# A change to a kernel

A Trainium2 kernel in raw Bass. Each change is traced through the code before it is run; then its result is given, and at the end why.

## The inputs

From the reference program:

~~~python
kernel_name = 'mk_decoder_preln_d1_seqx_r8_e332f2'
~~~

The reference program's inputs, by name, type and shape:

~~~text
x: float32 [64, 128, 128]
ctx_768: float32 [64, 77, 96]
L0_attn_attention_mask: int32 [8, 512]
L0_attn_Wq: float32 [128, 128]
L0_attn_bq: float32 [128]
L0_attn_Wk: float32 [128, 128]
L0_attn_bk: float32 [128]
L0_attn_Wv: float32 [128, 128]
L0_attn_bv: float32 [128]
L0_attn_Wd: float32 [128, 128]
L0_attn_bd: float32 [128]
L0_attn_gamma: float32 [128]
L0_attn_beta: float32 [128]
L0_xattn_Wq: float32 [128, 128]
L0_xattn_bq: float32 [128]
L0_xattn_Wk: float32 [96, 128]
L0_xattn_bk: float32 [128]
L0_xattn_Wv: float32 [96, 128]
L0_xattn_bv: float32 [128]
L0_xattn_Wo: float32 [128, 128]
L0_xattn_bo: float32 [128]
L0_ffn_router_w: float32 [8, 128]
L0_ffn_w1: float32 [8, 128, 512]
L0_ffn_w2: float32 [8, 512, 128]
~~~

## The kernel

This version passes the check below. Parts that the changes do not touch are left out, as marked.

~~~python
from contextlib import ExitStack
import concourse.bass as bass
from concourse import mybir
F32 = mybir.dt.float32
I32 = mybir.dt.int32
U32 = mybir.dt.uint32
ALU = mybir.AluOpType
ACT = mybir.ActivationFunctionType
AX = mybir.AxisListType
ds = bass.ds
P = 128
NB = 64
T = 4
NG = NB // T
NH, HD = 16, 8
HG = 4
NK, CK = 77, 96
# ... lines 18 to 27 stand in the diff
SCALE = HD ** -0.5
EPS = 1e-5
EPS_ATTN, EPS_ATTN_LN = 1e-6, 1e-12
V_BQ, V_BK, V_BV, V_BD, V_GAMMA, V_BETA, V_BQ2, V_BK2, V_BV2, V_BO2 = range(10)
NV = 10
W_Q, W_K, W_V, W_D, W_Q2, W_O2 = range(6)
USES = [("xnT", "L"), ("aoT", "R"), ("xn2T", "M"), ("q", "L"), ("x2", "R"), ("kp0", "L"), ("kp1", "L"),
        ("pv0", "X"), ("kv0", "L"), ("kv1", "L"), ("pvT0", "X"), ("nd0", "L"), ("nd1", "L"),
        ("cT", "L"), ("pv1", "X"), ("hs", "L"), ("pvT1", "X"), ("xn3T", "R"), ("pv2", "X"),
        ("k2T", "M"), ("pvT2", "X"), ("logits", "R"), ("q2T", "M"), ("pv3", "X"), ("v2", "M"), ("pvT3", "X")]
LAG = {"N": -1, "L": 0, "M": 1, "X": 2, "R": 3, "W": 4, "V": 5}
def runs(stage, i):
    return not isinstance(i, int) or 0 <= i - LAG[stage] < NG
def use_of(name, i):
    at = [n for n, _ in USES].index(name)
    bank = at % 2
    mine = [s for n, s in USES[bank::2]]
    if isinstance(i, int):
        before = sum(min(max(i - LAG[s], 0), NG) for s in mine)
    else:
        before = i * len(mine) - sum(LAG[s] for s in mine)
    return bank, before + sum(1 for n, s in USES[bank:at:2] if runs(s, i))
def decoder_layer(nc, x, ctxT, wA, wC, wr, w1, w2, vrow, vcol, out, expert_rows, y_rows):
    with ExitStack() as ctx:
        def sb(name, shape, dt=F32):
            return ctx.enter_context(nc.sbuf_tensor(name, shape, dt))
        def sem(name):
            return ctx.enter_context(nc.semaphore(name))
# ... lines 56 to 58 left out
        w1_s = sb("w1_s", [P, E * F])
        w2_s = sb("w2_s", [P, E * FC * P])
        vb = sb("vb", [P, NV, P])
        vc = sb("vc", [P, NV])
        ident = sb("ident", [P, P])
        ones = sb("ones", [P, P])
        before = sb("before", [P, P])
        bmask = sb("bmask", [P, P])
        hmask = sb("hmask", [P, HG])
        hmask16 = sb("hmask16", [P, NH])
        expo = sb("expo", [P, T])
        bq2s = sb("bq2s", [P, 1])
        bv2c = sb("bv2c", [P, P])
        bo_all = sb("bo_all", [P, P])
        tok_i = sb("tok_i", [P, NB], I32)
        e_i = sb("e_i", [P, 3, 2, E], I32)
        e_f = sb("e_f", [P, 3, 2, E])
# ... lines 76 to 89 stand in the diff
        qT = sb("qT", [P, T * P])
        kvb = sb("kvb", [P, T, 2 * P + 1])
        ek = sb("ek", [P, T, P])
        rk = sb("rk", [P, T, P])
        kk = sb("kk", [P, T, P])
        kvm = sb("kvm", [P, T, P + NH])
# ... lines 96 to 108 stand in the diff
        xn2 = sb("xn2", [P, T, P])
        xn2T = sb("xn2T", [P, T * P])
        cg = sb("cg", [CK, T * NK])
        q2 = sb("q2", [P, T * P])
        k2 = sb("k2", [P, T * NK])
        v2 = sb("v2", [NK, T, NH, 64])
        pvs = sb("pvs", [P, 2, 2 * P])
        kblk = sb("kblk", [P, T, HG, NK])
# ... lines 117 to 127 left out
        row = sb("row", [P, T, ROW])
# ... lines 129 to 145 left out
        slot = sb("slot", [P, T * 2], U32)
        cnt = sb("cnt", [P, 2 * E])
        cnt_i = sb("cnt_i", [P, 2 * E], I32)
        nt = sb("nt", [P, 2 * E])
        tail_f = sb("tail_f", [P, 2 * E])
        tail_i = sb("tail_i", [P, 2 * E], I32)
        ends = sb("ends", [P, 2, E])
        past = sb("past", [P, 2, 2, E])
        psum_ = sb("psum_", [P, 2, 2])
        rowf = sb("rowf", [P, 2])
# ... lines 156 to 168 stand in the diff
        S = ctx.enter_context(nc.psum_tensor("S", [P, HG, 512], F32))
        PT = [ctx.enter_context(nc.psum_tensor(f"PT{m}", [P, 512], F32)) for m in range(2)]
        ranks = S[:, HG - 1, HG * NK:HG * NK + 2 * T * 2 * E]
        weights_in, ffn_in, x_in, ctx_in = sem("weights_in"), sem("ffn_in"), sem("x_in"), sem("ctx_in")
        consts, zeroed, hmask_ready = sem("consts"), sem("zeroed"), sem("hmask_ready")
        vcopied, bo_filled, bo_ready = sem("vcopied"), sem("bo_filled"), sem("bo_ready")
        cleared = sem("cleared")
        filled = [sem(f"filled{m}") for m in range(2)]
        freed = [sem(f"freed{m}") for m in range(2)]
        stats, moments, rs_part, rs_ready = sem("stats"), sem("moments"), sem("rs_part"), sem("rs_ready")
        xn_ready, xb_ready, xbeta_ready = sem("xn_ready"), sem("xb_ready"), sem("xbeta_ready")
        eq_ready, qT_ready = sem("eq_ready"), sem("qT_ready")
        ek_ready, rk_ready, kk_ready = sem("ek_ready"), sem("rk_ready"), sem("kk_ready")
        kvm_ready, rdn_ready = sem("kvm_ready"), sem("rdn_ready")
        hstats, hmoments, hrs_part, hrs_ready = sem("hstats"), sem("hmoments"), sem("hrs_part"), sem("hrs_ready")
        hn_ready, hg_part, hg_ready, x1_ready, x1_kept = (sem("hn_ready"), sem("hg_part"), sem("hg_ready"),
                                                          sem("x1_ready"), sem("x1_kept"))
        stats2, moments2, rs2_part, rs2_ready = sem("stats2"), sem("moments2"), sem("rs2_part"), sem("rs2_ready")
        xn2_ready = sem("xn2_ready")
        kblk_ready, scored = sem("kblk_ready"), sem("scored")
        m_raw, m_clipped, z_ready, z_clipped, p_ready = (sem("m_raw"), sem("m_clipped"), sem("z_ready"),
                                                         sem("z_clipped"), sem("p_ready"))
        pt_filled, pt_freed, rd_ready = sem("pt_filled"), sem("pt_freed"), sem("rd_ready")
        stats3, moments3, rs3_part, rs3_ready = sem("stats3"), sem("moments3"), sem("rs3_part"), sem("rs3_ready")
        xn3_ready, chosen, placed, eg_ready, sent = (sem("xn3_ready"), sem("chosen"), sem("placed"),
                                                     sem("eg_ready"), sem("sent"))
# ... lines 195 to 203 stand in the diff
        CLEARS = 2 * NB * P // (P * 8) + 1
        block = ctx.enter_context(nc.Block())
        CHOOSE, PLACE = 12, 16
        def bc(ap, axis, n):
            ap = ap.unsqueeze(axis)
            shape = list(ap.shape)
            shape[axis] = n
            return ap.broadcast_to(shape)
        def group(t, g):
            return t[:, ds(g * T, T), :] if not isinstance(g, int) else t[:, g * T:(g + 1) * T, :]
        def wait_apart(eng, sem, count):
            if not isinstance(count, int):
                count = eng.to_reg(count)
            eng.wait_ge(consts, 5)
            eng.wait_ge(sem, count)
        def iterations(eng, body):
            for i in range(LAG["V"] + 1):
                body(i)
            with eng.Fori(LAG["V"] + 1, NG - 1) as i:
                body(i)
            for i in range(NG - 1, NG + LAG["V"]):
                body(i)
        def write_tails(sp):
# ... lines 227 to 363 stand in the diff
                ins.then_inc(table_steps, 1)
                done[0] += 1
                dve.wait_ge(table_steps, done[0])
# ... lines 367 to 374 stand in the diff
                                            ALU.mult, ALU.add))
# ... lines 376 to 382 stand in the diff
            step(dve.tensor_scalar(none[:], psum_[:, 0], float(E), float(EMPTY), ALU.is_ge, ALU.mult))
            step(dve.tensor_tensor(tab[:, 0:2], rowf[:], none[:], ALU.max))
            step(dve.tensor_scalar(tab[:, 0:2], tab[:, 0:2], float(EMPTY), None, ALU.min))
            step(dve.tensor_scalar(tab[:, 2:4], psum_[:, 0], float(E - 1), None, ALU.min))
            dve.tensor_copy(tab[:, 4:8], tab[:, 0:4]).then_inc(tab_ready, 1)
            dve.wait_ge(tabT_filled, 1)
# ... lines 389 to 395 stand in the diff
                g = r * 2 + u
                for k in range(2):
                    src = (y_rows[k][g * T * P:(g + 1) * T * P] if isinstance(g, int)
                           else y_rows[k][ds(g * (T * P), T * P)])
                    sp.dma_start(yb[:, u, k], src.rearrange("(b s) h -> s b h", s=P)).then_inc(y_in[u], 16)
            halves(sp, body)
        def halves(eng, body):
            for u in range(2):
                body(0, u)
            with eng.Fori(1, NG // 2) as r:
                for u in range(2):
                    body(r, u)
        def combine(dve):
            def body(r, u):
                dve.wait_ge(y_in[u], (r + 1) * 32)
                if not (isinstance(r, int) and r == 0):
                    dve.wait_ge(out_stored[u], r * 16)
                dve.tensor_tensor(ob[:, u], yb[:, u, 0], yb[:, u, 1], ALU.add).then_inc(y_added[u], 1)
                dve.wait_ge(y_added[u], r + 1)
                dve.tensor_tensor(ob[:, u], ob[:, u], group(xs, r * 2 + u), ALU.add).then_inc(out_ready[u], 1)
            halves(dve, body)
        def store_out(act):
            def body(r, u):
                g = r * 2 + u
                act.wait_ge(out_ready[u], r + 1)
                dst = out[g * T:(g + 1) * T] if isinstance(g, int) else out[ds(g * T, T)]
                act.dma_start(dst.rearrange("b s h -> s b h"), ob[:, u]).then_inc(out_stored[u], 16)
            halves(act, body)
# ... lines 424 to 426 left out
        def _(pe):
            pe.wait_ge(vcopied, 2)
            pe.matmul(PT[0][:, 0:P], bv2c[:], wA_s[:, W_O2], start=True, stop=True).then_inc(bo_filled, 1)
            pe.wait_ge(consts, 5)
            pe.wait_ge(bo_ready, 1)
            def begin(name, i):
                m, u = use_of(name, i)
                if not (isinstance(u, int) and u == 0):
                    pe.wait_ge(freed[m], u)
                return bank[m], filled[m]
            def scores(g, b, quadrants=range(HG)):
                n = g * T + b
                pe.wait_ge(kblk_ready, n + 1)
                for q in quadrants:
                    if not (isinstance(n, int) and n == 0):
                        pe.wait_ge(z_ready, n * 4 - 3 + q)
                    ins = pe.matmul(S[:, q, 0:HG * NK], q2[32 * q:32 * q + 32, b * P:(b + 1) * P],
                                    kblk[32 * q:32 * q + 32, b].rearrange("p h k -> p (h k)"),
                                    start=True, stop=True)
                    if q % 2:
                        ins.then_inc(scored, 1)
            def transposes(g, b, c):
                n = g * T + b
                if not (isinstance(n, int) and n == 0 and c < 2):
                    pe.wait_ge(pt_freed, n * 4 + c - 1)
                for h in range(HG):
                    at = (c * HG + h) * NK
                    ins = pe.transpose(PT[c % 2][0:NK, h * P:(h + 1) * P], z[:, b % 2, at:at + NK], ident[:])
                ins.then_inc(pt_filled, 1)
# ... lines 456 to 459 left out
            def by_values(g, b, i):
                n = g * T + b
                pv, done = begin(f"pv{b}", i)
                for q in range(HG):
                    pe.wait_ge(pt_freed, n * 4 + q + 1)
                    at = slice(64 * (q % 2), 64 * (q % 2) + 64)
                    for j in range(HG):
                        h = q * HG + j
                        ins = pe.matmul(pv[at, (q // 2) * P:(q // 2 + 1) * P], v2[:, b, h, :],
# ... lines 469 to 471 left out
                ins.then_inc(done, 1)
            def output_T(g, b, i):
# ... lines 474 to 476 left out
                for half in range(2):
                    ins = pe.transpose(dst[:, half * P:(half + 1) * P], pvs[:, b % 2, half * P:(half + 1) * P],
                                       ident[:])
                ins.then_inc(done, 1)
            def each_tile(name, i, lhsT, rhs, width=P, tiles=range(T)):
                dst, done = begin(name, i)
                for n, b in enumerate(tiles):
                    ins = pe.matmul(dst[:, n * width:(n + 1) * width], lhsT(b), rhs(b), start=True, stop=True)
                ins.then_inc(done, 1)
            def transpose_tiles(name, i, src):
                dst, done = begin(name, i)
                for b in range(T):
                    ins = pe.transpose(dst[:, b * P:(b + 1) * P], src(b), ident[:])
                ins.then_inc(done, 1)
            def part(ap):
                return lambda b: ap[:, b * P:(b + 1) * P]
            def body(i):
# ... lines 494 to 550 left out
                    each_tile("hs", i, part(cT), lambda b: wA_s[:, W_D])
# ... lines 552 to 579 left out
                if M:
                    dst, done = begin("v2", i)
                    for b in range(T):
                        ins = pe.matmul(dst[0:NK, b * P:(b + 1) * P], cg[:, b * NK:(b + 1) * NK], wC_s[:, 1],
                                        start=True, stop=True)
                    ins.then_inc(done, 1)
                if R:
                    pe.wait_ge(chosen, (gr + 1) * CHOOSE)
                    pe.wait_ge(z_ready, (gx * T + T) * 4 if X else NB * 4)
                    if not (isinstance(gr, int) and gr == 0):
# ... lines 590 to 603 left out
            iterations(pe, body)
            pe.wait_ge(tab_ready, 1)
            pe.transpose(bank[0][0:4, 0:P], tab[:, 4:8], ident[:]).then_inc(tabT_filled, 1)
            ffn_tensor(pe)
        @block.sync
        def _(sp):
            sp.dma_start(vb[:], vrow.unsqueeze(0).broadcast_to([P, NV, P])).then_inc(weights_in, 16)
            sp.dma_start(vc[:], vcol).then_inc(weights_in, 16)
            sp.dma_start(wA_s[:], wA).then_inc(weights_in, 16)
            sp.dma_start(wC_s[:], wC).then_inc(weights_in, 16)
            sp.dma_start(wr_s[:], wr).then_inc(weights_in, 16)
            def load_x(g):
                if not (isinstance(g, int) and g == 0):
                    sp.wait_ge(x_in, g * 16)
                src = x[ds(g * T, T)] if not isinstance(g, int) else x[g * T:(g + 1) * T]
                sp.dma_start(group(xs, g), src.rearrange("b s h -> s b h")).then_inc(x_in, 16)
            def load_ctx(g):
                c = T * NK
                if not (isinstance(g, int) and g == 0):
                    b, n = use_of("v2", g - 1 + LAG["M"])
                    sp.wait_ge(filled[b], n + 1)
                src = ctxT[:, ds(g * c, c)] if not isinstance(g, int) else ctxT[:, g * c:(g + 1) * c]
                sp.dma_start(cg[:], src).then_inc(ctx_in, 16)
# ... lines 627 to 629 left out
            sp.dma_start(w1_s[:], w1).then_inc(ffn_in, 16)
            sp.dma_start(w2_s[:], w2).then_inc(ffn_in, 16)
# ... lines 632 to 635 left out
            with sp.Fori(3, NG - 1) as g:
# ... lines 637 to 639 left out
            write_tails(sp)
            ffn_load(sp)
            load_y(sp)
        @block.scalar
        def _(act):
            act.wait_ge(zeroed, 2)
            for rows in y_rows:
# ... lines 647 to 653 stand in the diff
            act.activation(bv2c[:], ones[:], ACT.Copy, scale=vc[:, V_BV2:V_BV2 + 1]).then_inc(vcopied, 1)
            act.wait_ge(vcopied, 2)
            def empty(dst, name, i, cols=512, rows=P, **kw):
                b, n = use_of(name, i)
                act.wait_ge(filled[b], n + 1)
                if kw:
                    act.activation(dst, bank[b][0:rows, 0:cols], ACT.Identity, **kw).then_inc(freed[b], 1)
                else:
                    act.copy(dst, bank[b][0:rows, 0:cols]).then_inc(freed[b], 1)
# ... lines 663 to 666 left out
            def weights_T(g, b, quadrants):
                n = g * T + b
                for c in quadrants:
                    act.wait_ge(pt_filled, n * 4 + c + 1)
                    act.copy(pT[:, b % 2, c * 512:(c + 1) * 512], PT[c % 2][0:NK, :]).then_inc(pt_freed, 1)
            def products(b, i):
                empty(pvs[:, b % 2, :], f"pv{b}", i, cols=2 * P)
            def body(i):
# ... lines 675 to 682 left out
                if L:
                    b, n = use_of("q", i)
                    act.wait_ge(filled[b], n + 1)
                    act.activation(eq[:], bank[b][:], ACT.Exp, bias=vc[:, V_BQ:V_BQ + 1]).then_inc(eq_ready, 1)
                    act.activation(rq[:], bank[b][:], ACT.Relu, bias=vc[:, V_BQ:V_BQ + 1]).then_inc(freed[b], 1)
# ... lines 688 to 700 left out
                if W:
                    if not (isinstance(gw, int) and gw == 0):
                        act.wait_ge(sent, gw * (T * 2 * 16))
                    act.copy(row[:, :, 0:P], xn3[:]).then_inc(row_filled, 1)
# ... lines 705 to 729 left out
                if M:
                    m, u = use_of("v2", i)
                    act.wait_ge(filled[m], u + 1)
                    heads = bank[m][0:NK, :].rearrange("k (g j d) -> k g j d", j=HG, d=HD)
                    into = v2[:].rearrange("k b (q j) c -> k (b q) j c", j=HG)
                    for j in range(HG):
                        ins = act.copy(into[:, :, j, j * HD:(j + 1) * HD], heads[:, :, j, :])
                    ins.then_inc(freed[m], 1)
# ... lines 738 to 740 left out
            iterations(act, body)
            ffn_scalar(act)
            store_out(act)
        @block.gpsimd
        def _(pool):
# ... lines 746 to 748 left out
            pool.memset(tail[:], 0.0)
            pool.memset(carry[:], 0.0)
            pool.memset(ident[:], 0.0)
            pool.memset(before[:], 1.0)
            pool.memset(bmask[:], 1.0)
            pool.iota(tok_i[:], pattern=[[P, NB]], base=0, channel_multiplier=1)
            pool.iota(e_i[:, 0], pattern=[[E * REG, 2], [REG, E]], base=-1, channel_multiplier=0)
            pool.iota(e_i[:, 1], pattern=[[0, 2], [-1, E]], base=E, channel_multiplier=0)
            pool.iota(e_i[:, 2], pattern=[[0, 2], [1, E]], base=0, channel_multiplier=0)
            pool.iota(j_i[:], pattern=[[0, 1]], base=0, channel_multiplier=1)
            pool.memset(kvb[:], 1.0)
            pool.memset(v2[:], 0.0).then_inc(zeroed, 1)
# ... lines 761 to 767 stand in the diff
            pool.affine_select(out=before[:], in_=before[:], compare_op=ALU.is_ge, fill=0.0, base=0,
                               pattern=[[1, P]], channel_multiplier=-1)
            heads = bmask[:].rearrange("p (h d) -> p h d", d=HD)
            pool.affine_select(out=heads, in_=heads, compare_op=ALU.is_ge, fill=0.0, base=0,
                               pattern=[[-HD, NH], [0, HD]], channel_multiplier=1).then_inc(consts, 1)
            pool.wait_ge(consts, 2)
            pool.affine_select(out=heads, in_=heads, compare_op=ALU.is_ge, fill=0.0, base=HD - 1,
                               pattern=[[HD, NH], [0, HD]], channel_multiplier=-1).then_inc(consts, 1)
            pool.tensor_copy(e_f[:], e_i[:]).then_inc(consts, 1)
            pool.tensor_copy(j_f[:], j_i[:]).then_inc(consts, 1)
            def inverse_root(dst, variance, eps, moments, part, ready, g):
                wait_apart(pool, moments, g * T + T)
                pool.tensor_scalar(dst[:], variance, eps, None, ALU.add).then_inc(part, 1)
# ... lines 781 to 785 left out
            def body(i):
                N, L, M, R, V = (runs(stage, i) for stage in "NLMRV")
                gm, gr, gv = (i - LAG[stage] for stage in "MRV")
                if V:
                    pool.wait_ge(row_filled, gv + 1)
                    wait_apart(pool, placed, (gv + 1) * PLACE)
                    for b in range(T):
                        for k in range(2):
                            pool.indirect_dma_start(
                                out=expert_rows, out_offset=bass.IndirectOffsetOnAxis(
                                    ap=slot[:, b * 2 + k:b * 2 + k + 1], axis=0),
                                in_=row[:, b, :], in_offset=None,
                                bounds_check=EMPTY - 1, oob_is_err=False).then_inc(sent, 16)
                if L:
                    pool.wait_ge(xn_ready, i * T + T)
                    pool.tensor_tensor(xb[:], xn[:], bc(vb[:, V_BD], 1, T), ALU.add).then_inc(xb_ready, 1)
                    pool.tensor_tensor(xbeta[:], group(xs, i), bc(vb[:, V_BETA], 1, T), ALU.add)\
                        .then_inc(xbeta_ready, 1)
                if R:
                    inverse_root(rs3, mv3[:, :, 1], EPS, moments3, rs3_part, rs3_ready, gr)
                if L:
                    inverse_root(hrs, hmv[:, :, 1], EPS_ATTN_LN, hmoments, hrs_part, hrs_ready, i)
                    pool.wait_ge(hn_ready, i * T + T)
                    pool.tensor_tensor(hg[:], hn[:], bc(vb[:, V_GAMMA], 1, T), ALU.mult).then_inc(hg_ready, 1)
                if M:
                    m, u = use_of("k2T", i)
                    pool.wait_ge(freed[m], u + 1)
                    for b in range(T):
                        pool.tensor_tensor(kblk[:, b], bc(k2[:, b * NK:(b + 1) * NK], 1, HG),
                                           bc(hmask[:], 2, NK), ALU.mult).then_inc(kblk_ready, 1)
                if L:
                    inverse_root(rs2, mv2[:, :, 1], EPS, moments2, rs2_part, rs2_ready, i)
                if N:
                    inverse_root(rs, mv[:, :, 1], EPS, moments, rs_part, rs_ready, i + 1)
                if L:
                    wait_apart(pool, x1_ready, i + 1)
                    pool.tensor_tensor(group(xs, i), x1[:], bc(bo_all[:], 1, T), ALU.add).then_inc(x1_kept, 1)
            inverse_root(rs, mv[:, :, 1], EPS, moments, rs_part, rs_ready, 0)
            iterations(pool, body)
            ffn_scatter(pool)
        @block.vector
        def _(dve):
            dve.wait_ge(consts, 5)
            dve.tensor_reduce(hmask[:], bmask[:].rearrange("p (q j d) -> p j q d", q=HG, d=HD)[:, :, :, 0],
                              AX.X, ALU.add).then_inc(hmask_ready, 1)
# ... lines 831 to 833 left out
            dve.tensor_tensor(bo_all[:], PT[0][:, 0:P], vb[:, V_BO2], ALU.add).then_inc(bo_ready, 1)
            def moments_of(src, st, mv, sem_stats, sem_moments, g):
                for b in range(T):
                    dve.bn_stats(st[:, b, :], src(b)).then_inc(sem_stats, 1)
# ... lines 838 to 840 left out
            def normal(dst, src, mv, rs, rs_ready, ready, g):
                dve.wait_ge(rs_ready, g + 1)
                for b in range(T):
                    dve.tensor_scalar(dst(b), src(b), mv[:, b, 0:1], rs[:, b:b + 1], ALU.subtract, ALU.mult)\
# ... lines 845 to 848 left out
            def softmax_shift(g, b):
                n = g * T + b
                for half in range(2):
# ... lines 852 to 862 left out
                    for q in range(2):
                        c = (2 * half + q) * HG * NK
                        dve.scalar_tensor_tensor(
# ... lines 866 to 868 left out
                            op0=ALU.max, op1=ALU.subtract).then_inc(z_ready, 1)
                dve.wait_ge(z_ready, n * 4 + 4)
                dve.tensor_scalar(z[:, b % 2, :], z[:, b % 2, :], 0.0, None, ALU.min).then_inc(z_clipped, 1)
            def softmax_divide(g, b, i):
# ... lines 873 to 878 left out
                dve.tensor_tensor(ao[:, b, :].rearrange("p (q j d) -> p q j d", j=HG, d=HD),
                                  pv[:, :, 0:32].rearrange("p q (j d) -> p q j d", d=HD),
                                  bc(rd[:], 3, HD), ALU.mult).then_inc(freed[m], 1)
            def choose(g, i):
                done = [0]
                def step(ins):
                    ins.then_inc(chosen, 1)
                    done[0] += 1
# ... lines 887 to 890 left out
                dve.tensor_copy(lg[:], bank[m][:, 0:T * E].rearrange("p (b e) -> p b e", e=E)).then_inc(freed[m], 1)
                dve.wait_ge(freed[m], u + 1)
                src = lg
                for k in range(2):
# ... lines 895 to 904 left out
                    if k == 0:
# ... lines 906 to 909 left out
                        src = low
                step(dve.tensor_tensor(gap[:], top[:, 1, :], top[:, 0, :], ALU.subtract))
                assert done[0] == CHOOSE
            def place(g):
                done = [0]
                def step(ins):
                    ins.then_inc(placed, 1)
                    done[0] += 1
# ... lines 918 to 951 left out
            def body(i):
# ... lines 953 to 956 left out
                if R:
# ... lines 958 to 960 left out
                    dve.tensor_tensor(group(xs, gr), bank[m][:].rearrange("p (b h) -> p b h", b=T),
                                      group(xs, gr), ALU.add).then_inc(freed[m], 1)
                if L:
                    for half in range(2):
                        m, u = use_of(f"kp{half}", i)
                        dve.wait_ge(filled[m], u + 1)
                        dve.tensor_tensor(kvb[:, 2 * half:2 * half + 2, 0:2 * P],
                                          bank[m][:].rearrange("p (b h) -> p b h", b=2),
                                          bc(vb[:, V_BK:V_BV + 1].rearrange("p a h -> p (a h)"), 1, 2),
                                          ALU.add).then_inc(freed[m], 1)
# ... lines 971 to 1010 left out
                if L:
                    m, u = use_of("hs", i)
                    dve.wait_ge(filled[m], u + 1)
                    dve.wait_ge(xb_ready, i + 1)
                    dve.tensor_tensor(hs[:], bank[m][:].rearrange("p (b h) -> p b h", b=T), xb[:], ALU.add)\
                       .then_inc(freed[m], 1)
                    wait_apart(dve, freed[m], u + 1)
                    moments_of(lambda b: hs[:, b, :], hst, hmv, hstats, hmoments, i)
# ... lines 1019 to 1022 left out
                if L:
                    normal(lambda b: hn[:, b, :], lambda b: hs[:, b, :], hmv, hrs, hrs_ready, hn_ready, i)
# ... lines 1025 to 1028 left out
                if L:
                    dve.wait_ge(hg_ready, i + 1)
                    dve.wait_ge(xbeta_ready, i + 1)
                    dve.tensor_tensor(x1[:], hg[:], xbeta[:], ALU.add).then_inc(x1_ready, 1)
                    wait_apart(dve, x1_ready, i + 1)
                    moments_of(lambda b: x1[:, b, :], st2, mv2, stats2, moments2, i)
# ... lines 1035 to 1037 left out
                if L:
                    normal(lambda b: xn2[:, b, :], lambda b: x1[:, b, :], mv2, rs2, rs2_ready, xn2_ready, i)
# ... lines 1040 to 1046 left out
            def attention_divide(i, half):
                m, u = use_of(f"nd{half}", i)
                pair = slice(2 * half, 2 * half + 2)
                got = bank[m][:, 0:2 * (P + NH)].rearrange("p (b h) -> p b h", b=2)
# ... lines 1051 to 1053 left out
                dve.tensor_tensor(cx[:, pair, :].rearrange("p b (h d) -> p b h d", d=HD),
                                  got[:, :, 0:P].rearrange("p b (h d) -> p b h d", d=HD),
                                  bc(rdn[:, pair, :], 3, HD), ALU.mult).then_inc(freed[m], 1)
# ... lines 1057 to 1059 left out
            iterations(dve, body)
            make_tables(dve)
            ffn_vector(dve)
            combine(dve)
def kernel(**inputs):
# ... lines 1065 to 1071 left out
    arrays = {
        "x": a["x"],
        "ctxT": a["ctx_768"].reshape(NB * NK, CK).T,
        "wA": np.stack([a[A + "Wq"].T, a[A + "Wk"].T, a[A + "Wv"].T, a[A + "Wd"].T, a[C + "Wq"], a[C + "Wo"]], axis=1),
        "wC": np.stack([a[C + "Wk"], a[C + "Wv"]], axis=1),
        "wr": a[M + "router_w"].T,
        "w1": a[M + "w1"].transpose(1, 0, 2).reshape(P, E * F),
        "w2": a[M + "w2"].reshape(E, FC, P, P).transpose(2, 0, 1, 3).reshape(P, E * FC * P),
        "vrow": np.stack(vectors),
        "vcol": np.stack(vectors, axis=1),
    }
    arrays = {k: np.ascontiguousarray(v) for k, v in arrays.items()}
# ... lines 1084 to 1090 stand in the diff
    return r.results[0]["out"]
~~~

## The check

Each version is built for the chip and then run in the instruction-level simulator with its race detector on. The run must end, and the outputs must be finite and agree with the reference within bounds. A version can fail by a data race, a semaphore race, a deadlock, NaN or inf, wrong values, a read of memory that it has not written, or a refusal by the build. The simulator fills memory that was never written with NaN and refuses most reads of bytes that still belong to an earlier tile.

## Change 1, to the kernel above

~~~diff
--- before.py
+++ after.py
@@ -18,10 +18,12 @@
 E, F = 8, 512
 FC = F // P
 CAP = max(1, int(1.25 * NB * P / E * 2))
-REG = CAP + P
+B = 2
+BLK = B * P
+REG = CAP + BLK
 NREG = 2 * E
 EMPTY = NREG * REG
-NTILE = NB + E
+NBLK = NB // B + E
 ROW = P + 3
 BIG = float(1 << 20)
 CLAMP = 10000.0
@@ -76,14 +78,14 @@
         j_i = sb("j_i", [P, 1], I32)
         j_f = sb("j_f", [P, 1])
         zeros = sb("zeros", [P, 1024])
-        tail = sb("tail", [P, ROW])
+        tail = sb("tail", [P, B, ROW])
         xs = sb("xs", [P, NB, P])
         st = sb("st", [P, T, 6])
         mv = sb("mv", [P, T, 2])
         rs = sb("rs", [P, T])
         xn = sb("xn", [P, T, P])
-        xb = sb("xb", [P, T, P])
-        xbeta = sb("xbeta", [P, T, P])
+        xb_xbeta = sb("xb_xbeta", [P, 2 * T, P])
+        xb, xbeta = xb_xbeta[:, 0:T], xb_xbeta[:, T:2 * T]
         xnT = sb("xnT", [P, T * P])
         eq = sb("eq", [P, T * P])
         rq = sb("rq", [P, T * P])
@@ -96,13 +98,13 @@
         rdn = sb("rdn", [P, T, NH])
         cx = sb("cx", [P, T, P])
         cT = sb("cT", [P, T * P])
-        hs = sb("hs", [P, T, P])
+        hs_hn = sb("hs_hn", [P, 2 * T, P])
+        hs, hn = hs_hn[:, 0:T], hs_hn[:, T:2 * T]
         hst = sb("hst", [P, T, 6])
         hmv = sb("hmv", [P, T, 2])
         hrs = sb("hrs", [P, T])
-        hn = sb("hn", [P, T, P])
-        hg = sb("hg", [P, T, P])
-        x1 = sb("x1", [P, T, P])
+        x1_hg = sb("x1_hg", [P, 2 * T, P])
+        x1, hg = x1_hg[:, 0:T], x1_hg[:, T:2 * T]
         st2 = sb("st2", [P, T, 6])
         mv2 = sb("mv2", [P, T, 2])
         rs2 = sb("rs2", [P, T])
@@ -156,13 +158,15 @@
         none = sb("none", [P, 2])
         tab = sb("tab", [P, 8])
         tab_i = sb("tab_i", [4, P], I32)
-        xt = sb("xt", [P, 4, ROW])
-        meta = sb("meta", [P, 4, 3])
-        xtT = sb("xtT", [P, 2, P])
-        hid = sb("hid", [P, 2, F])
-        hT = sb("hT", [P, 2, F])
-        ys = sb("ys", [P, 4, P])
-        yt = sb("yt", [P, 4, 1], U32)
+        xt = sb("xt", [P, 4, B, ROW])
+        meta = sb("meta", [P, 4, B, 3])
+        xtT = sb("xtT", [P, 2, BLK])
+        hT = z[:, :, 0:FC * BLK]
+        w1_e = hs_hn[:].rearrange("p (s a) h -> p s (a h)", s=2)
+        w2_e = xb_xbeta[:].rearrange("p (s a) h -> p s (a h)", s=2)
+        ys = x1_hg[:].rearrange("p (s a) h -> p s a h", a=B)
+        yT = eq[:].rearrange("p (s c) -> p s c", s=2)
+        yt = sb("yt", [P, 4, B], U32)
         yb = w1_s[:, 0:4 * T * P].rearrange("p (s k b h) -> p s k b h", s=2, k=2, b=T)
         ob = w1_s[:, 4 * T * P:6 * T * P].rearrange("p (s b h) -> p s b h", s=2, b=T)
         bank = [ctx.enter_context(nc.psum_tensor(f"bank{m}", [P, 512], F32)) for m in range(2)]
@@ -195,9 +199,10 @@
         ranked, ranks_read, row_filled = sem("ranked"), sem("ranks_read"), sem("row_filled")
         table_steps, tails_known, tails_in = sem("table_steps"), sem("tails_known"), sem("tails_in")
         tab_ready, tabT_filled, tables_ready = sem("tab_ready"), sem("tabT_filled"), sem("tables_ready")
-        xt_in, xt_used, meta_ready, xtT_ready, h_filled, hid_ready, hT_filled, hT_ready, y_filled, ys_ready, \
+        w1_ready, w2_ready = ([sem(f"{name}{m}") for m in range(4)] for name in ("w1_ready", "w2_ready"))
+        xt_in, xt_used, meta_ready, xtT_ready, h_filled, hT_ready, yT_filled, yT_ready, y_filled, ys_ready, \
             y_sent = ([sem(f"{name}{m}") for m in range(4)] for name in (
-                "xt_in", "xt_used", "meta_ready", "xtT_ready", "h_filled", "hid_ready", "hT_filled", "hT_ready",
+                "xt_in", "xt_used", "meta_ready", "xtT_ready", "h_filled", "hT_ready", "yT_filled", "yT_ready",
                 "y_filled", "ys_ready", "y_sent"))
         y_in, y_added, out_ready, out_stored = ([sem(f"{name}{m}") for m in range(2)] for name in (
             "y_in", "y_added", "out_ready", "out_stored"))
@@ -227,137 +232,155 @@
             sp.wait_ge(tails_known, 1)
             sp.wait_ge(sent, NG * T * 2 * 16)
             for r in range(NREG):
-                at = sp.value_load(tail_i[0:1, r:r + 1], min_val=0, max_val=EMPTY - P)
-                sp.dma_start(expert_rows[ds(at, P), :], tail[:]).then_inc(tails_in, 16)
+                at = sp.value_load(tail_i[0:1, r:r + 1], min_val=0, max_val=EMPTY - BLK)
+                sp.dma_start(expert_rows[ds(at, BLK), :].rearrange("(p a) r -> p a r", a=B), tail[:]).then_inc(tails_in, 16)
         def ffn(eng, body, last):
             for k in range(2):
                 for step in range(8):
                     body(k, step // 4, step % 4)
-                with eng.Fori(2, NTILE // 4) as r:
+                with eng.Fori(2, NBLK // 4) as r:
                     for u in range(4):
                         body(k, r, u)
                 for u in range(last):
-                    body(k, NTILE // 4, u)
-        def tile_at(k, r, u, lag):
-            if isinstance(r, int) and not 0 <= 4 * r + u - lag < NTILE:
+                    body(k, NBLK // 4, u)
+        def block_at(k, r, u, lag):
+            if isinstance(r, int) and not 0 <= 4 * r + u - lag < NBLK:
                 return None
-            return (u - lag) % 4, k * (NTILE // 4) + r + (u - lag) // 4, r * 4 + (u - lag)
+            return (u - lag) % 4, k * (NBLK // 4) + r + (u - lag) // 4, r * 4 + (u - lag)
+        def block_before(slot, used, back):
+            at, n = (slot - back) % 4, used + (slot - back) // 4
+            return None if isinstance(n, int) and n < 0 else (at, n)
+        def entry(row, j):
+            return tab_i[row:row + 1, j:j + 1] if isinstance(j, int) else tab_i[row:row + 1, ds(j, 1)]
         def ffn_load(sp):
             sp.wait_ge(tables_ready, 1)
             sp.wait_ge(tails_in, NREG * 16)
             sp.wait_ge(cleared, CLEARS * 16)
             def body(k, r, u):
-                t = tile_at(k, r, u, 0)
+                t = block_at(k, r, u, 0)
                 if t is None:
                     return
                 slot, used, j = t
                 if not (isinstance(used, int) and used == 0):
                     sp.wait_ge(xt_used[slot], used)
                     sp.wait_ge(meta_ready[slot], used)
-                col = j if isinstance(j, int) else None
-                src = tab_i[k:k + 1, j:j + 1] if col is not None else tab_i[k:k + 1, ds(j, 1)]
-                at = sp.value_load(src, min_val=0, max_val=EMPTY)
-                sp.dma_start(xt[:, slot, :], expert_rows[ds(at, P), :]).then_inc(xt_in[slot], 16)
+                at = sp.value_load(entry(k, j), min_val=0, max_val=EMPTY)
+                sp.dma_start(xt[:, slot], expert_rows[ds(at, BLK), :].rearrange("(p a) r -> p a r", a=B))\
+                  .then_inc(xt_in[slot], 16)
             ffn(sp, body, 0)
-        def ffn_vector(dve):
-            def body(k, r, u):
-                t = tile_at(k, r, u, 0)
-                if t is not None:
-                    slot, used, _ = t
-                    n2 = slot % 2
-                    dve.wait_ge(xt_in[slot], (used + 1) * 16)
-                    if not (isinstance(used, int) and used == 0):
-                        dve.wait_ge(ys_ready[slot], used)
-                    dve.tensor_copy(meta[:, slot, :], xt[:, slot, P:ROW]).then_inc(meta_ready[slot], 1)
-                    dve.wait_ge(xt_used[slot], used + 1)
-                    dve.tensor_copy(xtT[:, n2, :], bank[n2][:, 0:P]).then_inc(xtT_ready[slot], 1)
-                t = tile_at(k, r, u, 1)
-                if t is not None:
-                    slot, used, _ = t
-                    dve.wait_ge(h_filled[slot], used + 1)
-                    dve.tensor_copy(hid[:, slot % 2, :], S[:, slot % 2, :]).then_inc(hid_ready[slot], 1)
-                t = tile_at(k, r, u, 3)
-                if t is not None:
-                    slot, used, _ = t
-                    if not (isinstance(used, int) and used == 0):
-                        dve.wait_ge(y_sent[slot], used * 16)
-                    dve.tensor_copy(yt[:, slot, :], meta[:, slot, 0:1].bitcast(I32))
-                    dve.wait_ge(y_filled[slot], used + 1)
-                    dve.tensor_scalar(ys[:, slot, :], PT[slot % 2][:, 0:P], meta[:, slot, 1 + k:2 + k], None,
-                                      ALU.mult).then_inc(ys_ready[slot], 1)
-            ffn(dve, body, 3)
-        def ffn_scalar(act):
-            def body(k, r, u):
-                t = tile_at(k, r, u, 2)
-                if t is not None:
-                    slot, used, _ = t
-                    act.wait_ge(hT_filled[slot], used + 1)
-                    act.activation(hT[:, slot % 2, :], S[:, 2 + slot % 2, :], ACT.Gelu).then_inc(hT_ready[slot], 1)
-            ffn(act, body, 2)
-        def ffn_scatter(pool):
-            def body(k, r, u):
-                t = tile_at(k, r, u, 3)
-                if t is not None:
-                    slot, used, _ = t
-                    wait_apart(pool, ys_ready[slot], used + 1)
-                    pool.indirect_dma_start(
-                        out=y_rows[k], out_offset=bass.IndirectOffsetOnAxis(ap=yt[:, slot, :], axis=0),
-                        in_=ys[:, slot, :], in_offset=None,
-                        bounds_check=NB * P - 1, oob_is_err=False).then_inc(y_sent[slot], 16)
-            ffn(pool, body, 3)
         def ffn_tensor(pe):
             pe.wait_ge(ffn_in, 32)
             pe.wait_ge(tables_ready, 1)
             pe.wait_ge(z_ready, NB * 4)
             pe.wait_ge(pt_freed, NB * 4)
             def body(k, r, u):
-                t = tile_at(k, r, u, 0)
+                t = block_at(k, r, u, 0)
                 if t is not None:
                     slot, used, _ = t
                     pe.wait_ge(xt_in[slot], (used + 1) * 16)
-                    p = tile_before(slot, used, 2)
+                    p = block_before(slot, used, 2)
                     if p is not None:
                         pe.wait_ge(xtT_ready[p[0]], p[1] + 1)
-                    pe.transpose(bank[slot % 2][:, 0:P], xt[:, slot, 0:P], ident[:]).then_inc(xt_used[slot], 1)
-                t = tile_at(k, r, u, 1)
-                if t is not None:
-                    slot, used, j = t
-                    src = tab_i[2 + k:3 + k, j:j + 1] if isinstance(j, int) else tab_i[2 + k:3 + k, ds(j, 1)]
-                    e = pe.value_load(src, min_val=0, max_val=E - 1)
-                    pe.wait_ge(xtT_ready[slot], used + 1)
-                    p = tile_before(slot, used, 2)
-                    if p is not None:
-                        pe.wait_ge(hid_ready[p[0]], p[1] + 1)
-                    pe.matmul(S[:, slot % 2, :], xtT[:, slot % 2, :], w1_s[:, ds(e * F, F)],
-                              start=True, stop=True).then_inc(h_filled[slot], 1)
-                t = tile_at(k, r, u, 2)
+                    for a in range(B):
+                        ins = pe.transpose(bank[slot % 2][:, a * P:(a + 1) * P], xt[:, slot, a, 0:P], ident[:])
+                    ins.then_inc(xt_used[slot], 1)
+                t = block_at(k, r, u, 1)
                 if t is not None:
                     slot, used, _ = t
-                    pe.wait_ge(hid_ready[slot], used + 1)
-                    p = tile_before(slot, used, 2)
+                    pe.wait_ge(w1_ready[slot], used + 1)
+                    pe.wait_ge(xtT_ready[slot], used + 1)
+                    p = block_before(slot, used, 2)
                     if p is not None:
                         pe.wait_ge(hT_ready[p[0]], p[1] + 1)
                     for c in range(FC):
-                        ins = pe.transpose(S[:, 2 + slot % 2, c * P:(c + 1) * P],
-                                           hid[:, slot % 2, c * P:(c + 1) * P], ident[:])
-                    ins.then_inc(hT_filled[slot], 1)
-                t = tile_at(k, r, u, 3)
+                        ins = pe.matmul(S[:, 2 * (slot % 2) + c // 2, (c % 2) * BLK:(c % 2 + 1) * BLK],
+                                        w1_e[:, slot % 2, c * P:(c + 1) * P], xtT[:, slot % 2, :], start=True, stop=True)
+                    ins.then_inc(h_filled[slot], 1)
+                t = block_at(k, r, u, 2)
                 if t is not None:
-                    slot, used, j = t
-                    src = tab_i[2 + k:3 + k, j:j + 1] if isinstance(j, int) else tab_i[2 + k:3 + k, ds(j, 1)]
-                    e = pe.value_load(src, min_val=0, max_val=E - 1)
+                    slot, used, _ = t
+                    pe.wait_ge(w2_ready[slot], used + 1)
                     pe.wait_ge(hT_ready[slot], used + 1)
-                    p = tile_before(slot, used, 2)
+                    p = block_before(slot, used, 2)
                     if p is not None:
                         pe.wait_ge(ys_ready[p[0]], p[1] + 1)
                     for c in range(FC):
-                        ins = pe.matmul(PT[slot % 2][:, 0:P], hT[:, slot % 2, c * P:(c + 1) * P],
-                                        w2_s[:, ds(e * (FC * P) + c * P, P)], start=(c == 0), stop=(c == FC - 1))
+                        ins = pe.matmul(PT[slot % 2][:, 0:BLK], w2_e[:, slot % 2, c * P:(c + 1) * P],
+                                        hT[:, slot % 2, c * BLK:(c + 1) * BLK], start=(c == 0), stop=(c == FC - 1))
+                    ins.then_inc(yT_filled[slot], 1)
+                t = block_at(k, r, u, 3)
+                if t is not None:
+                    slot, used, _ = t
+                    pe.wait_ge(yT_ready[slot], used + 1)
+                    for a in range(B):
+                        ins = pe.transpose(PT[slot % 2][:, BLK + a * P:BLK + (a + 1) * P],
+                                           yT[:, slot % 2, a * P:(a + 1) * P], ident[:])
                     ins.then_inc(y_filled[slot], 1)
             ffn(pe, body, 3)
-        def tile_before(slot, used, back):
-            at, n = (slot - back) % 4, used + (slot - back) // 4
-            return None if isinstance(n, int) and n < 0 else (at, n)
+        def ffn_vector(dve):
+            def body(k, r, u):
+                t = block_at(k, r, u, 0)
+                if t is not None:
+                    slot, used, j = t
+                    e = dve.value_load(entry(2 + k, j), min_val=0, max_val=E - 1)
+                    p = block_before(slot, used, 2)
+                    if p is not None:
+                        wait_apart(dve, h_filled[p[0]], p[1] + 1)
+                    dve.tensor_copy(w1_e[:, slot % 2, :], w1_s[:, ds(e * F, F)]).then_inc(w1_ready[slot], 1)
+                    dve.wait_ge(xt_in[slot], (used + 1) * 16)
+                    if not (isinstance(used, int) and used == 0):
+                        dve.wait_ge(ys_ready[slot], used)
+                    dve.tensor_copy(meta[:, slot], xt[:, slot, :, P:ROW]).then_inc(meta_ready[slot], 1)
+                    dve.wait_ge(xt_used[slot], used + 1)
+                    dve.tensor_copy(xtT[:, slot % 2, :], bank[slot % 2][:, 0:BLK]).then_inc(xtT_ready[slot], 1)
+                t = block_at(k, r, u, 2)
+                if t is not None:
+                    slot, used, _ = t
+                    dve.wait_ge(yT_filled[slot], used + 1)
+                    dve.tensor_copy(yT[:, slot % 2, :], PT[slot % 2][:, 0:BLK]).then_inc(yT_ready[slot], 1)
+                t = block_at(k, r, u, 3)
+                if t is not None:
+                    slot, used, _ = t
+                    if not (isinstance(used, int) and used == 0):
+                        dve.wait_ge(y_sent[slot], used * B * 16)
+                    dve.tensor_copy(yt[:, slot, :], meta[:, slot, :, 0].bitcast(I32))
+                    dve.wait_ge(y_filled[slot], used + 1)
+                    for a in range(B):
+                        ins = dve.tensor_scalar(ys[:, slot, a, :], PT[slot % 2][:, BLK + a * P:BLK + (a + 1) * P],
+                                                meta[:, slot, a, 1 + k:2 + k], None, ALU.mult)
+                    ins.then_inc(ys_ready[slot], 1)
+            dve.wait_ge(ffn_in, 32)
+            dve.wait_ge(tables_ready, 1)
+            ffn(dve, body, 3)
+        def ffn_scalar(act):
+            def body(k, r, u):
+                t = block_at(k, r, u, 1)
+                if t is not None:
+                    slot, used, j = t
+                    e = act.value_load(entry(2 + k, j), min_val=0, max_val=E - 1)
+                    p = block_before(slot, used, 2)
+                    if p is not None:
+                        wait_apart(act, yT_filled[p[0]], p[1] + 1)
+                    act.copy(w2_e[:, slot % 2, :], w2_s[:, ds(e * (FC * P), FC * P)]).then_inc(w2_ready[slot], 1)
+                    act.wait_ge(h_filled[slot], used + 1)
+                    q = 2 * (slot % 2)
+                    act.activation(hT[:, slot % 2, :], S[:, q:q + 2, :].rearrange("p q c -> p (q c)"), ACT.Gelu)\
+                       .then_inc(hT_ready[slot], 1)
+            act.wait_ge(ffn_in, 32)
+            act.wait_ge(tables_ready, 1)
+            ffn(act, body, 1)
+        def ffn_scatter(pool):
+            def body(k, r, u):
+                t = block_at(k, r, u, 3)
+                if t is not None:
+                    slot, used, _ = t
+                    wait_apart(pool, ys_ready[slot], used + 1)
+                    for a in range(B):
+                        pool.indirect_dma_start(
+                            out=y_rows[k], out_offset=bass.IndirectOffsetOnAxis(ap=yt[:, slot, a:a + 1], axis=0),
+                            in_=ys[:, slot, a, :], in_offset=None,
+                            bounds_check=NB * P - 1, oob_is_err=False).then_inc(y_sent[slot], 16)
+            ffn(pool, body, 3)
         def make_tables(dve):
             done = [0]
             def step(ins):
@@ -367,8 +390,8 @@
             step(dve.tensor_scalar(cnt[:], carry[:, 0, :], float(CAP), None, ALU.min))
             step(dve.tensor_tensor(tail_f[:], cnt[:], e_f[:, 0].rearrange("p k e -> p (k e)"), ALU.add))
             dve.tensor_scalar(tail_i[:], tail_f[:], 1.0, None, ALU.add).then_inc(tails_known, 1)
-            step(dve.tensor_scalar(cnt_i[:], cnt[:], float(P - 1), None, ALU.add))
-            step(dve.tensor_scalar(cnt_i[:], cnt_i[:], P.bit_length() - 1, None, ALU.arith_shift_right))
+            step(dve.tensor_scalar(cnt_i[:], cnt[:], float(BLK - 1), None, ALU.add))
+            step(dve.tensor_scalar(cnt_i[:], cnt_i[:], BLK.bit_length() - 1, None, ALU.arith_shift_right))
             step(dve.tensor_copy(nt[:], cnt_i[:]))
             for k in range(2):
                 step(dve.tensor_tensor_scan(ends[:, k, :], ones[:, 0:E], nt[:, k * E:(k + 1) * E], 0.0,
@@ -376,7 +399,7 @@
             step(dve.tensor_scalar(past[:, 0], ends[:], j_f[:], None, ALU.is_le))
             step(dve.tensor_tensor(past[:, 1], past[:, 0], nt[:].rearrange("p (k e) -> p k e", k=2), ALU.mult))
             step(dve.tensor_reduce(psum_[:], past[:], AX.X, ALU.add))
-            step(dve.tensor_scalar(rowf[:], psum_[:, 1], j_f[:], -float(P), ALU.subtract, ALU.mult))
+            step(dve.tensor_scalar(rowf[:], psum_[:, 1], j_f[:], -float(BLK), ALU.subtract, ALU.mult))
             step(dve.scalar_tensor_tensor(out=rowf[:], in0=psum_[:, 0], scalar=float(REG), in1=rowf[:],
                                           op0=ALU.mult, op1=ALU.add))
             step(dve.tensor_scalar(rowf[:, 1:2], rowf[:, 1:2], float(E * REG), None, ALU.add))
@@ -389,7 +412,7 @@
             dve.tensor_copy(tab_i[:], bank[0][0:4, 0:P]).then_inc(tables_ready, 1)
         def load_y(sp):
             for slot in range(4):
-                sp.wait_ge(y_sent[slot], 2 * (NTILE // 4) * 16)
+                sp.wait_ge(y_sent[slot], 2 * (NBLK // 4) * B * 16)
             def body(r, u):
                 if not (isinstance(r, int) and r == 0):
                     sp.wait_ge(y_added[u], r)
@@ -647,7 +670,7 @@
                 flat = rows.rearrange("(a p r) h -> a p (r h)", p=P, r=8)
                 for a in range(flat.shape[0]):
                     act.dma_start(flat[a], zeros[:]).then_inc(cleared, 16)
-            act.dma_start(expert_rows[EMPTY:EMPTY + P, :], tail[:]).then_inc(cleared, 16)
+            act.dma_start(expert_rows[EMPTY:EMPTY + BLK, :].rearrange("(p a) r -> p a r", a=B), tail[:]).then_inc(cleared, 16)
             act.wait_ge(weights_in, 80)
             act.mul(bq2s[:], vc[:, V_BQ2:V_BQ2 + 1], SCALE).then_inc(vcopied, 1)
             act.wait_ge(consts, 1)
@@ -761,7 +784,7 @@
             pool.wait_ge(zeroed, 1)
             for j in range(HG):
                 pool.memset(v2[:].rearrange("k b (q j) c -> k (b q) j c", j=HG)[:, :, j, 32 + j:33 + j], 1.0)
-            pool.iota(tail[:, P:P + 1].bitcast(I32), pattern=[[0, 1]], base=int(BIG), channel_multiplier=0)\
+            pool.iota(tail[:, :, P].bitcast(I32), pattern=[[0, B]], base=int(BIG), channel_multiplier=0)\
                 .then_inc(zeroed, 1)
             pool.affine_select(out=ident[:], in_=ident[:], compare_op=ALU.not_equal, fill=1.0, base=0,
                                pattern=[[-1, P]], channel_multiplier=1)
@@ -1084,7 +1107,7 @@
     nc = bacc.Bacc("TRN2", target_bir_lowering=False, num_devices=1)
     args = [nc.dram_tensor(k, v.shape, F32, kind="ExternalInput").ap() for k, v in arrays.items()]
     out = nc.dram_tensor("out", [NB, P, P], F32, kind="ExternalOutput").ap()
-    expert_rows = nc.dram_tensor("expert_rows", [EMPTY + P, ROW], F32, kind="Internal").ap()
+    expert_rows = nc.dram_tensor("expert_rows", [EMPTY + BLK, ROW], F32, kind="Internal").ap()
     y_rows = [nc.dram_tensor(f"y_rows{k}", [NB * P, P], F32, kind="Internal").ap() for k in range(2)]
     decoder_layer(nc, *args, out, expert_rows, y_rows)
     r = run_bass_kernel_spmd(nc, [arrays], core_ids=[0])
~~~

### Trace

1. Hunks in order.
 - Constants: `BLK = 256`, `REG = CAP + BLK`, `NBLK = NB // B + E`.
 - Buffers: `tail` gains an axis. `xb`/`xbeta`, `hs`/`hn` and `x1`/`hg` become halves of joint tensors.
 - FFN buffers: `xt`, `meta`, `xtT` and `yt` grow, and `hid` goes. `hT` lies on `z`, `w1_e` on `hs_hn`, `w2_e` on `xb_xbeta`, `ys` on `x1_hg`, `yT` on `eq`.
 - Semaphores: `w1_ready`, `w2_ready`, `yT_filled`, `yT_ready` come; `hid_ready`, `hT_filled` go.
 - FFN bodies: all five engines are rewritten on `bank`, `S` and `PT`.
 - `make_tables`, `load_y`, the spare-block DMA, the `iota` and the `expert_rows` size follow `BLK`.

2. Numbers. `CAP` = int(1.25·64·128/8·2) = 2560, `REG` = 2816, `EMPTY` = 16·2816 = 45056, `NBLK` = 40, 10 uses per slot and `k`. Per `k`, the sum of ceil(cnt/256) is at most 8192/256 + 8 = 40. The last tail starts at most at 15·2816 + 2560 = 44800 = `EMPTY - BLK`, the `max_val`. A region's last block ends before cnt + 256, so the 256-row tail covers its remainder. The empty block reads rows 45056 to 45311, which exist and are written under `cleared`. All read rows are written.

3. Tables. The shift is `BLK.bit_length() - 1` = 8, and the row is region start + (j − first)·256 through `-float(BLK)`. The `EMPTY` max and min stay. The largest j is 39, inside the 128 columns of `tab_i`. Closed.

4. Row layout. `"(p a) r -> p a r"` puts row 2p+a in partition p. Transpose a puts it at column a·128+p of `bank[...][:, 0:256]`; `xtT`, `hT` and `yT` keep that order; the transpose back lands at `BLK + a * P`, and `meta[:, slot, a, 1 + k:2 + k]` and `yt[:, slot, a:a + 1]` use the same a. Aligned. The strided views `meta[:, slot, :, 0]` and `tail[:, :, P]` are cast between types of one size.

5. Products. `w1_e` chunk c is [128 inputs, 128 features] and `xtT` is [128, 256], so the output holds features by tokens. Chunk c goes to bank 2·(slot%2)+c//2, columns (c%2)·256, and the flattened two-bank read gives c·256, as `hT` is indexed. Does the second `start=True` in a bank harm the first? The Trainium skill (PSUM) says it clears bits, not data; neither product accumulates further. `w2_e` chunk c is [features, outputs], so `PT` gets outputs by tokens over four consecutive matmuls. Each output is at most one bank. The activation reads two banks; the skill (Advanced Engine Details) says trn2 allows that in one instruction.

6. Views. `ys` is [P,4,2,128] from 8·128; `w1_e` and `w2_e` are [P,2,512]; `yT` is [P,2,256] from 512. `hT` takes 1024 columns of `z`, whose shape is left out, but the transposes read columns to 15·77+77 = 1232 on two slots. Space shrinks, since `hid`, `hT` and `ys` free 10 KiB per partition against less than 6 KiB added.

7. Old contents: can an earlier reader still be at work?
 - `w1_e` (vector): `hn` is read by gpsimd, and vector waits `hg_ready` before forming `x1`. `hs` has vector readers in the printed lines.
 - `w2_e` (scalar): `xb` and `xbeta` are read by vector. Scalar waits `tables_ready`, which vector raises after its loop, past `wait_apart(dve, x1_ready, i + 1)`.
 - `ys` (vector): the last `x1` reader on another engine is gpsimd's `x1_kept` add. Later gpsimd work, such as `inverse_root(rs3, ...)` and the V scatters, precedes `sent`, `tails_in` and `xt_in`, and vector waits `xt_in` before any `ys`.
 - `hT` on `z`: PE waits `pt_freed` NB*4, and scalar waits `h_filled` from after that.
 - `yT` on `eq`: vector's write is behind `yT_filled`. The line that forms `qT` is left out; printed consumers are behind the main loop.

8. Is `w1_s` loaded before vector reads it, and free before `yb` lands? `dve.wait_ge(ffn_in, 32)` closes the first; scalar has the same wait for `w2_s`. `load_y` waits 2·10·2·16 = 640 on each `y_sent`, exactly two DMAs per block for 20 uses, downstream of every `w1_ready`. Closed.

9. Reuse for block n.
 - Vector waits `h_filled` of n−2, freeing both `w1_e[n%2]` and `xtT[n%2]`.
 - PE's transpose into `bank[n%2]` waits `xtT_ready` of n−2.
 - `S` banks wait `hT_ready` of n−2.
 - Scalar waits `yT_filled` of n−2, freeing `w2_e` and `hT`.
 - `yT[n%2]`: block n−2's `y_filled` was waited at vector step n+1, while block n's copy is at step n+2.
 - `yt` and `ys` wait `used * B * 16`. Scatter n+4 follows `ys_ready` of n+4, so only the two DMAs of one use are ever in flight on the semaphore.

10. `PT` shares one bank between the two stages: can vector read one half while PE writes the other? Transposes of n wait `yT_ready` of n, so the left-half read is over. Matmuls of n+2 wait `ys_ready` of n, so the right-half reads are over. Within PE step n, lag 2 and lag 3 use opposite parities, so no transpose clears bits inside an open accumulation. No collision as the skill (PSUM) describes.

11. Deadlock. PE step n needs: lag 0, `xtT_ready` of n−2; lag 1, `w1_ready` and `xtT_ready` of n−1 from vector step n−1; lag 2, `hT_ready` of n−2 from scalar step n−1 and `ys_ready` of n−4 from vector step n−1; lag 3, `yT_ready` of n−3 from vector step n−1. Vector step n needs `h_filled` of n−2 from PE step n−1, then `xt_used` of n, `yT_filled` of n−2 and `y_filled` of n−3 from PE step n in that order. Scalar needs `h_filled` of n−1 from PE step n lag 1. No cycle.

12. Trips. Steps 0–7 are unrolled: at step 0, `block_before(0, 0, 2)` is None; at step 2 it is (0, 0). At step 8 (r=2, u=0), lag 3 gives slot 1, used 1, block 5. The drain has r=10: scalar u=0 gives block 39, PE, vector and gpsimd u=2 give lag-3 block 39. At k=1, j=0, the predecessor is slot 2, use 9, block 38. Counts match.

13. First PSUM use. `bank[0]` is read into `tab_i` before `tables_ready`, which PE waits. `bank[1]` last holds `logits`, freed by vector and waited as `freed[m]` before `tables_ready`. The `ranks` part of `S` is vector's, also before it. `PT` is covered by `pt_freed`.

14. New operands: `value_load` on vector and scalar follows each engine's own `tables_ready` wait; the dynamic slices reach at most column 4096. SBUF copies by these engines are legal, and gpsimd touches no PSUM. The semaphores grow by 8.

15. Forecast: no fault is found. The riskiest new access is the split `PT` bank, closed by `pe.wait_ge(yT_ready[slot], used + 1)` and `pe.wait_ge(ys_ready[p[0]], p[1] + 1)`. Left-out readers of the aliased buffers are the remaining doubt. A pass is expected.

Verdict before the run: it passes the check (chance of passing: 82 in 100).

### Result

The version passed the check.

## Why change 1 passed

A near version failed with a data race:

~~~text
RaceCondition: Single-core race (core 0)
READ(tab_i) without proper synchronization with prior op WRITE(tab_i) which is DVE instruction #2215, but this READ is only synchronized with DVE instructions through #2214.
Prior Instruction I-8495 : DVE TensorCopy wait:S[tabT_filled]>=1 out=[dt.int32@tab_i_set:[[128, 4], [1, 128]]] in=[dt.float32@bank0_set:[[512, 4], [1, 128]]]  update:S[tables_ready]++1
Current Instruction I-8498 : DVE TensorLoad wait:S[ffn_in]>=32 out=[R[DVE_tmp_load_tab_i_8497]] in=[dt.int32@tab_i_set+256:[[128, 1], [1, 1]]] 
~~~

From that version to this one:

~~~diff
--- before.py
+++ after.py
@@ -351,4 +351,5 @@
                     ins.then_inc(ys_ready[slot], 1)
             dve.wait_ge(ffn_in, 32)
+            dve.wait_ge(tables_ready, 1)
             ffn(dve, body, 3)
         def ffn_scalar(act):
~~~

The easiest place to break was Vector's new role as a reader of the expert table. Before this change the printed `ffn_vector` loaded no table entry; now `dve.value_load(entry(2 + k, j), ...)` opens each block and chooses the slice of `w1_s`. The table is written by Vector itself: `dve.tensor_copy(tab_i[:], bank[0][0:4, 0:P]).then_inc(tables_ready, 1)`.

Program order does not settle that pair. The message states the rule that decides: the read needs synchronization with write #2215, and in the near version it had it only through #2214. That write is I-8495, which raises `tables_ready`; the reader is the TensorLoad I-8498, waiting only for `ffn_in` at 32. The weight loads say nothing about the table.

The one line between the versions, `dve.wait_ge(tables_ready, 1)`, makes Vector wait for the completion of its own copy before `ffn(dve, body, 3)`. The VectorE page gives the matching rule for consecutive Vector ops: a same-engine read-after-write is not safe without a semaphore. It does not measure a register load, so the near version's effect on a chip is not run.

The trace in hindsight. The forecast was right. Step 14 decided it: "`value_load` on vector and scalar follows each engine's own `tables_ready` wait". It closed the near version's fault in a clause, without naming Vector as the table's writer too; step 15 put the main risk in the shared `PT` bank. The recount agrees: 40 blocks per `k`, last tail 44800, 640 on each `y_sent`, 8 more semaphores. Step 7 leaned in part on Gpsimd's issue order after the `x1_kept` add and on left-out lines for `eq`; step 6 left the shape of `z` open. The pass settles those for the simulator, and its race detector reported nothing on the split `PT` bank; the chip was not run.

To carry over. When a change makes an engine load registers from a table that the same engine wrote, look for a wait that covers that write, or an explicit drain, before the first load; a wait on another input that says nothing about the table does not order it.
